# A change to a kernel

A Trainium2 kernel in Tile for eight cores. Each change is traced through the code before it is run; then its result is given, and at the end why.

## The inputs

From the reference program:

~~~python
kernel_name = 'mk_macaron_d1_jaxref_r4_d8c627'
~~~

The reference program's inputs, by name, type and shape, before any split over the cores:

~~~text
L0_attn_resid: bfloat16 [4, 1024, 512]
L0_attn_norm_w: bfloat16 [512]
L0_attn_W_skip: bfloat16 [512, 1024]
L0_attn_W_in: bfloat16 [512, 1024]
L0_attn_conv_w: bfloat16 [4, 1, 1024]
L0_attn_conv_b: bfloat16 [1024]
L0_attn_W_delta_1: bfloat16 [1024, 128]
L0_attn_W_delta_2: bfloat16 [128, 1024]
L0_attn_b_delta_2: bfloat16 [1024]
L0_attn_W_B: bfloat16 [1024, 16]
L0_attn_W_C: bfloat16 [1024, 16]
L0_attn_A_log: bfloat16 [1024, 16]
L0_attn_W_D: bfloat16 [1024]
L0_attn_W_out: bfloat16 [1024, 512]
L0_ffn_W_up: bfloat16 [2048, 512]
L0_ffn_W_gate: bfloat16 [2048, 512]
L0_ffn_W_down: bfloat16 [512, 2048]
~~~

## The kernel

This version passes the check below. Lines that stand in the diff are not repeated here, as marked.

~~~python
import numpy as np
import concourse.bass as bass
from concourse import mybir
bf = mybir.dt.bfloat16
f32 = mybir.dt.float32
A = mybir.AluOpType
AF = mybir.ActivationFunctionType
AX = mybir.AxisListType
RG = [list(range(8))]
AB = ("core_a", "core_b")
ABH = ("core_a", "core_b", "hbm")
# ... lines 12 to 17 stand in the diff
        "L0_attn_W_skip": (None, "hbm"),
        "L0_attn_W_in": (None, "hbm"),
        "L0_attn_conv_w": (None, None, "hbm"),
        "L0_attn_conv_b": ("hbm",),
        "L0_attn_W_delta_1": ("hbm", None),
        "L0_attn_W_delta_2": (None, "hbm"),
        "L0_attn_b_delta_2": ("hbm",),
        "L0_attn_W_B": ("hbm", None),
        "L0_attn_W_C": ("hbm", None),
        "L0_attn_A_log": ("hbm", None),
        "L0_attn_W_D": ("hbm",),
        "L0_attn_W_out": ("hbm", None),
        "L0_ffn_W_up": (ABH, None),
        "L0_ffn_W_gate": (ABH, None),
        "L0_ffn_W_down": (None, ABH),
    }
def kernel(tc, ins, outs):
    nc = tc.nc
    V, G, S, P = nc.vector, nc.gpsimd, nc.scalar, nc.tensor
    out = outs[0]
    sb = tc.sbuf_pool(name="const", bufs=1)
    with (
        tc.sbuf_pool(name="const", bufs=1) as cp,
        tc.sbuf_pool(name="work", bufs=2) as wp,
        tc.sbuf_pool(name="hp", bufs=3) as hp,
        tc.psum_pool(name="ps", bufs=4) as ps,
        tc.psum_pool(name="psb", bufs=3) as psb,
        tc.psum_pool(name="psy", bufs=1) as psy,
    ):
        def allgather(dst, src):
            with tc.collective(replica_groups=RG, shared_outs=[dst], sems=1) as cc:
                inc = cc.remote_dma_broadcast_einops(
                    dst, src, remote_sem=cc.sems[0], repeat="R p f -> S p R f")
                cc.wait_inc(cc.sems[0], inc, acquire=[dst])
        ta = wp.tile([128, 8, 512], bf, name="ta", tag="rv", bufs=2)
        tb = wp.tile([128, 8, 512], bf, name="tb", tag="rv", bufs=2)
        tq1 = wp.tile([128, 2048], bf, name="tq1", tag="dB", bufs=4)
        tq2 = wp.tile([128, 2048], bf, name="tq2", tag="dB", bufs=4)
        wu = ta[:, 0:2, :]
        wg = ta[:, 2:4, :]
        wd = ta[:, 4:6, :].rearrange("p a (b e) -> p (a b) e", e=256)
        junk = ta[:, 6:8, :].rearrange("p a d -> p (a d)")
        nc.sync.dma_start(out=wu, in_=ins["L0_ffn_W_up"].rearrange("(a p) d -> p a d", p=128))
        nc.scalar.dma_start(out=wg, in_=ins["L0_ffn_W_gate"].rearrange("(a p) d -> p a d", p=128))
        nc.sync.dma_start(out=wd, in_=ins["L0_ffn_W_down"].rearrange("(a p) e -> p a e", p=128))
        par_sp = nc.sync.partition_id() % 2
        xs = []
        resid = ins["L0_attn_resid"]
        for c, (st, L) in enumerate(CHUNKS):
            T = L // 2
            xc = cp.tile([128, 512], bf, name=f"x{c}")
            nc.sync.dma_start(
                out=xc[:], in_=resid[0, st:st + L, :].rearrange("(j t) d -> j t d", j=2)[bass.ds(par_sp, 1), :, :].rearrange("j t d -> (j t) d"))
            xs.append(xc)
        par_v = nc.vector.partition_id() % 2
        pb_v = (nc.vector.partition_id() // 2) * 2
        ident = cp.tile([128, 128], bf, name="ident")
        idn = nc.inline_tensor(np.eye(128, dtype=np.float32))
        nc.gpsimd.dma_start(out=ident[:], in_=idn[:])
        ones = cp.tile([128, 128], f32, name="ones")
        G.memset(ones[:], 1.0)
        negh = cp.tile([128, 1], f32, name="negh")
        G.memset(negh[:], -0.5)
        stats = cp.tile([128, 3], f32, name="stats")
        V.tensor_reduce(out=stats[:, 0:1], in_=wu.rearrange("p a d -> p (a d)"), op=A.add, axis=AX.X, apply_absolute_value=True)
        S.activation(junk, wg.rearrange("p a d -> p (a d)"), AF.Abs, accum_out=stats[:, 1:2])
        V.tensor_reduce(out=stats[:, 2:3], in_=wd.rearrange("p a d -> p (a d)"), op=A.add, axis=AX.X, apply_absolute_value=True)
        stall = cp.tile([128, 8, 3], f32, name="stall")
        allgather(stall[:], stats[:])
        raws = []
        for iw, (w, na, nb) in enumerate(((wu, 2, 4), (wg, 2, 4), (wd, 4, 2))):
            pt = ps.tile([128, 1024], bf, name="pt", tag="w")
            for b_ in range(nb):
                for a_ in range(na):
                    k_ = b_ * na + a_ if iw == 2 else a_ * nb + b_
                    P.transpose(pt[:, k_ * 128:(k_ + 1) * 128], w[:, a_, b_ * 128:(b_ + 1) * 128], ident[:])
            raw = tb[:, iw * 2:iw * 2 + 2, :].rearrange("p a d -> p (a d)")
            S.copy(raw, pt[:])
            raws.append(raw)
        pst = ps.tile([128, 24], f32, name="pst", tag="w")
        P.matmul(pst[:], ones[:], stall[:].rearrange("p r k -> p (r k)"), start=True, stop=True)
        tot = cp.tile([128, 3], f32, name="tot")
        V.tensor_reduce(out=tot[:], in_=pst[:].rearrange("p (r k) -> p k r", k=3), op=A.add, axis=AX.X)
        scl = cp.tile([128, 3], f32, name="scl")
        V.tensor_scalar(out=scl[:], in0=tot[:], scalar1=1.0 / (2048 * 512), scalar2=1e-8, op0=A.mult, op1=A.add)
        thr = cp.tile([128, 3], f32, name="thr")
        V.tensor_scalar(out=thr[:], in0=scl[:], scalar1=0.5, scalar2=None, op0=A.mult)
        nthr = cp.tile([128, 3], f32, name="nthr")
        V.tensor_scalar(out=nthr[:], in0=scl[:], scalar1=-0.5, scalar2=None, op0=A.mult)
        fs = cp.tile([128, 1], f32, name="fs")
        V.tensor_scalar(out=fs[:], in0=scl[:, 0:1], scalar1=scl[:, 1:2], scalar2=0.25, op0=A.mult, op1=A.mult)
        V.tensor_scalar(out=fs[:], in0=fs[:], scalar1=scl[:, 2:3], scalar2=None, op0=A.mult)
        q1 = tq1[:]
        q2 = tq2[:, 0:1024]
        wq1 = cp.tile([128, 2, 8, 1024], bf, name="wq1")
        wq2 = cp.tile([128, 8, 1024], bf, name="wq2")
        def quant(dst, src, tmp, k):
            V.tensor_scalar(out=tmp, in0=src, scalar1=nthr[:, k:k + 1], scalar2=None, op0=A.is_lt)
            V.scalar_tensor_tensor(out=dst, in0=src, scalar=thr[:, k:k + 1], in1=tmp, op0=A.is_gt, op1=A.subtract)
        for a_ in range(2):
            for k in range(2):
                quant(q1[:, a_ * 1024 + k * 512:a_ * 1024 + (k + 1) * 512], raws[k][:, a_ * 512:(a_ + 1) * 512],
                      (junk, tq2[:, 1024:2048])[k][:, a_ * 512:(a_ + 1) * 512], k)
            allgather(wq1[:, a_, :, :], q1[:, a_ * 1024:(a_ + 1) * 1024])
        quant(q2, raws[2], tb[:, 6:8, :].rearrange("p a d -> p (a d)"), 2)
        allgather(wq2[:], q2)
        vrow = wp.tile([8, 512], bf, name="vrow", tag="th")
        nc.scalar.dma_start(out=vrow[0:4, :], in_=ins["L0_attn_conv_w"].rearrange("k o e -> k (o e)"))
        nc.scalar.dma_start(out=vrow[4:5, :], in_=ins["L0_attn_conv_b"][:].unsqueeze(0))
        nc.scalar.dma_start(out=vrow[5:6, :], in_=ins["L0_attn_b_delta_2"][:].unsqueeze(0))
        nc.scalar.dma_start(out=vrow[6:7, :], in_=ins["L0_attn_W_D"][:].unsqueeze(0))
        nc.scalar.dma_start(out=vrow[7:8, :], in_=ins["L0_attn_norm_w"][:].unsqueeze(0))
        win = cp.tile([128, 4, 512], bf, name="win")
        wsk = cp.tile([128, 4, 512], bf, name="wsk")
        w1 = cp.tile([128, 4, 128], bf, name="w1")
        w2 = cp.tile([128, 512], bf, name="w2")
        wbc = cp.tile([128, 4, 32], bf, name="wbc")
        alog = cp.tile([128, 4, 16], bf, name="alog")
        wout = cp.tile([128, 4, 512], bf, name="wout")
        cbm = cp.tile([128, 512], bf, name="cbm")
        G.memset(cbm[:], 0.0)
        nc.scalar.dma_start(out=win[:], in_=ins["L0_attn_W_in"].rearrange("(a p) e -> p a e", p=128))
        nc.scalar.dma_start(out=wsk[:], in_=ins["L0_attn_W_skip"].rearrange("(a p) e -> p a e", p=128))
        nc.scalar.dma_start(out=w1[:], in_=ins["L0_attn_W_delta_1"].rearrange("(a p) e -> p a e", p=128))
        nc.scalar.dma_start(out=w2[:], in_=ins["L0_attn_W_delta_2"][:, :])
        nc.scalar.dma_start(out=wbc[:, :, 0:16], in_=ins["L0_attn_W_B"].rearrange("(a p) e -> p a e", p=128))
        nc.scalar.dma_start(out=wbc[:, :, 16:32], in_=ins["L0_attn_W_C"].rearrange("(a p) e -> p a e", p=128))
        nc.scalar.dma_start(out=alog[:], in_=ins["L0_attn_A_log"].rearrange("(a p) e -> p a e", p=128))
        nc.scalar.dma_start(out=wout[:], in_=ins["L0_attn_W_out"].rearrange("(a p) e -> p a e", p=128))
        nc.scalar.dma_start(out=cbm[0:1, :], in_=ins["L0_attn_conv_b"][:].unsqueeze(0))
        pv = ps.tile([128, 4, 8], bf, name="pv", tag="w")
        for a_ in range(4):
            P.transpose(pv[:, a_, :], vrow[:, a_ * 128:(a_ + 1) * 128], ident[0:8, 0:8])
        vt = cp.tile([128, 4, 8], f32, name="vt")
        V.tensor_copy(vt[:], pv[:])
        wD = cp.tile([128, 4], f32, name="wD")
        G.tensor_scalar(out=wD[:], in0=vt[:, :, 6], scalar1=0.5, scalar2=None, op0=A.mult)
        for a_ in range(4):
            G.tensor_scalar(out=win[:, a_, :], in0=win[:, a_, :], scalar1=vt[:, a_, 7:8], scalar2=None, op0=A.mult)
            G.tensor_scalar(out=wsk[:, a_, :], in0=wsk[:, a_, :], scalar1=vt[:, a_, 7:8], scalar2=None, op0=A.mult)
        G.tensor_scalar(out=w1[:], in0=w1[:], scalar1=0.5, scalar2=None, op0=A.mult)
        G.tensor_scalar(out=wbc[:, :, 0:16], in0=wbc[:, :, 0:16], scalar1=0.5, scalar2=None, op0=A.mult)
        G.tensor_scalar(out=wbc[:, :, 16:32], in0=wbc[:, :, 16:32], scalar1=0.25, scalar2=None, op0=A.mult)
        A3 = cp.tile([128, 4, 16], f32, name="A3")
        S.activation(A3[:], alog[:], AF.Exp)
        V.tensor_scalar(out=A3[:], in0=A3[:], scalar1=-1.0, scalar2=None, op0=A.mult)
        dgw = cp.tile([128, 4, 4, 128], bf, name="dgw")
        dgD = cp.tile([128, 4, 128], bf, name="dgD")
        for et in range(NE):
            for k in range(4):
                V.tensor_scalar(out=dgw[:, et, k, :], in0=ident[:], scalar1=vt[:, et, k:k + 1], scalar2=None, op0=A.mult)
            V.tensor_scalar(out=dgD[:, et, :], in0=ident[:], scalar1=wD[:, et:et + 1], scalar2=None, op0=A.mult)
        onesb = cp.tile([128, 256], bf, name="onesb")
        G.memset(onesb[:], 1.0)
        bcp = cp.tile([128, 2, 128], bf, name="bcp")
        G.memset(bcp[:], 0.0)
        NA = 4
        abuf = []
        for i in range(NA):
            at = cp.tile([128, 2, 256], f32, name=f"a{i}")
            G.memset(at[:], 0.0)
            abuf.append(at)
# ... lines 180 to 251 stand in the diff
            else:
                V.tensor_copy(xp[:, :, 0:4], state[c - 1]["xp"][:, :, L:L + 4])
            cs["xp"] = xp
            V.tensor_copy(
                xp[:, :, 4:L + 4].rearrange("p k (j t) -> p j k t", j=2),
                rv[:, bass.ds(pb_v, 2), :].rearrange("p j (k t) -> p j k t", k=4))
            yield
        def stB(c):
            st, L = CHUNKS[c]
            cs = state[c]
            xp = cs["xp"]
# ... lines 263 to 285 stand in the diff
            for et in range(NE):
                P.matmul(p1[:, 0:256], w1[:, et, :], xi[:, et, :], start=(et == 0), stop=(et == 3))
# ... lines 288 to 293 stand in the diff
            for h2 in range(2):
                pk = ps.tile([128, 2, L], f32, name="pk", tag="w")
                for e2 in range(2):
# ... lines 297 to 338 stand in the diff
                if c == 0:
                    for n in range(NS):
                        V.tensor_scalar(out=dB[j][:, n, :], in0=ident[:], scalar1=bcp[:, j, n:n + 1], scalar2=None, op0=A.mult)
                else:
# ... lines 343 to 406 stand in the diff
            yg = cs["yg"]
            rr = []
            for j in range(2):
                s3 = wp.tile([128, 512], bf, name="s3", tag="s3")
# ... lines 411 to 420 stand in the diff
            for j in range(2):
                V.tensor_tensor(out=tz[:, j:j + 1, :], in0=rr[j][:, bass.ds(pb_v, 1), :], in1=rr[j][:, bass.ds(pb_v + 1, 1), :], op=A.add)
            V.tensor_tensor(out=x2[:].unsqueeze(1), in0=cs["xy"][:].unsqueeze(1), in1=tz[:, bass.ds(par_v, 1), :], op=A.add)
            o = wp.tile([128, 512], bf, name="o", tag="o", bufs=1)
            yield from ffn(x2, o)
            r4 = wp.tile([128, 8, 512], bf, name="r4", tag="rv", bufs=2)
            allgather(r4[:], o[:])
# ... lines 428 to 458 stand in the diff
~~~

## The check

Each version is built for the chip and then run in the instruction-level simulator with its race detector on. The run must end, and the outputs must be finite and agree with the reference within bounds. A version can fail by a data race, a semaphore race, a deadlock, NaN or inf, wrong values, a read of memory that it has not written, or a refusal by the build. The simulator fills memory that was never written with NaN and refuses most reads of bytes that still belong to an earlier tile. Tile gives a tile its slot at its first write; tiles of one tag take their slots in the order in which the code first writes them, while other ready work may be reordered; a deadlock over slots is found when the kernel is built. The race detector takes semaphore waits and drains, with what follows from them, as order. Queue order serves between TensorE's matmuls and transposes, except in the row-tile case below; on another engine it does not order a compute instruction's write after an earlier compute instruction's read, whatever the distance. It also counts as data races, when nothing orders them, two engines on one PSUM bank and 32-partition quadrant, reads included; two matmuls from different row tiles of one tiling mode into one bank and quadrant; and two Pool instructions in which different Q7 cores both read or both write the same 16 partitions, the cores being counted from each operand's start partition. A wait on an engine's compute instruction covers its earlier compute instructions. Most reads of SBUF or PSUM bytes last written under another tensor's name are refused, padding included.

## Change 1, to the kernel above

~~~diff
--- before.py
+++ after.py
@@ -12,6 +12,7 @@
 CHUNKS = [(0, 256), (256, 256), (512, 256), (768, 256)]
 NE = 4
 NS = 16
+HID = 1
 def input_shard_spec():
     return {
         "L0_attn_resid": (AB, None, None),
@@ -180,72 +181,81 @@
         hst = cp.tile([128, 4, 16], bf, name="hst")
         sgu = cp.tile([128, 1], f32, name="sgu")
         V.tensor_scalar(out=sgu[:], in0=scl[:, 0:1], scalar1=0.5, scalar2=None, op0=A.mult)
-        def ln_stats(x, tag):
+        def norm(x, xn):
             bs = wp.tile([128, 6], f32, name="bs", tag="bs")
             V.bn_stats(bs[:], x)
             mv = wp.tile([128, 2], f32, name="mv", tag="mv")
             V.bn_aggr(mv[:], bs[:])
-            ve = wp.tile([128, 1], f32, name="ve", tag="ve")
-            G.tensor_scalar(out=ve[:], in0=mv[:, 1:2], scalar1=1e-5, scalar2=None, op0=A.add)
             r = wp.tile([128, 1], f32, name="r", tag="r")
-            G.tensor_tensor(out=r[:], in0=ve[:], in1=negh[:], op=A.pow)
+            V.tensor_scalar(out=r[:], in0=mv[:, 1:2], scalar1=1e-5, scalar2=-0.5, op0=A.add, op1=A.pow)
+            V.tensor_scalar(out=xn, in0=x, scalar1=mv[:, 0:1], scalar2=r[:], op0=A.subtract, op1=A.mult)
             return mv, r
         def transposed(xn, dst):
             pt = ps.tile([128, 4, 128], bf, name="ptx", tag="w")
             for k in range(4):
                 P.transpose(pt[:, k, :], xn[:, k * 128:(k + 1) * 128], ident[:])
+            yield
             S.copy(dst, pt[:].rearrange("p k t -> p (k t)"))
+            yield
         def ffn(x, res):
-            mv, r = ln_stats(x[:], "f")
             xn = wp.tile([128, 512], bf, name="xn", tag="xn")
-            V.tensor_scalar(out=xn[:], in0=x[:], scalar1=mv[:, 0:1], scalar2=r[:], op0=A.subtract, op1=A.mult)
+            norm(x[:], xn[:])
+            yield
             xT = wp.tile([128, 512], bf, name="xT", tag="xT")
-            transposed(xn, xT[:])
-            yield
-            hid = wp.tile([128, 16, 128], bf, name="hid", tag="hid", bufs=1)
-            for g in range(4):
-                pu = ps.tile([128, 512], f32, name="pu", tag="w")
-                pg = ps.tile([128, 512], f32, name="pg", tag="w")
-                for off, pp in ((0, pu), (512, pg)):
-                    for i in range(4):
-                        mt = g * 4 + i
-                        for dk in range(4):
-                            c0 = off + dk * 128
-                            P.matmul(pp[:, i * 128:(i + 1) * 128], wq1[:, mt // 8, mt % 8, c0:c0 + 128], xT[:, dk * 128:(dk + 1) * 128], start=(dk == 0), stop=(dk == 3))
-                th = wp.tile([128, 512], bf, name="th", tag="th")
-                S.activation(th[:], pu[:], AF.Tanh, scale=sgu[:])
+            yield from transposed(xn, xT[:])
+            hid = wp.tile([128, 16, 128], bf, name="hid", tag="hid", bufs=HID)
+            def mm(g, off, pp):
+                for i in range(4):
+                    mt = g * 4 + i
+                    for dk in range(4):
+                        c0 = off + dk * 128
+                        P.matmul(pp[:, i * 128:(i + 1) * 128], wq1[:, mt // 8, mt % 8, c0:c0 + 128], xT[:, dk * 128:(dk + 1) * 128], start=(dk == 0), stop=(dk == 3))
+            def combine(g, th, pu, pg):
                 vv = wp.tile([128, 512], bf, name="vv", tag="vv")
                 V.scalar_tensor_tensor(out=vv[:], in0=th[:], scalar=1.0, in1=pu[:], op0=A.add, op1=A.mult)
                 V.tensor_tensor(out=hid[:, g * 4:(g + 1) * 4, :].rearrange("p m t -> p (m t)"), in0=vv[:], in1=pg[:], op=A.mult)
-                yield
+            prev = None
+            for g in range(4):
+                pu = ps.tile([128, 512], f32, name="pu", tag="w")
+                mm(g, 0, pu)
+                if prev:
+                    combine(*prev)
+                yield
+                th = wp.tile([128, 512], bf, name="th", tag="th")
+                S.activation(th[:], pu[:], AF.Tanh, scale=sgu[:])
+                pg = ps.tile([128, 512], f32, name="pg", tag="w")
+                mm(g, 512, pg)
+                yield
+                prev = (g, th, pu, pg)
+            combine(*prev)
             pd = ps.tile([128, 512], f32, name="pd", tag="w")
             for mt in range(16):
                 P.matmul(pd[:], hid[:, mt, :], wq2[:, mt % 8, (mt // 8) * 512:(mt // 8 + 1) * 512], start=(mt == 0), stop=(mt == 15))
+                if mt % 4 == 3:
+                    yield
             V.scalar_tensor_tensor(out=res[:], in0=pd[:], scalar=fs[:], in1=x[:], op0=A.mult, op1=A.add)
-            yield
         state = {}
         def stA(c):
             st, L = CHUNKS[c]
             cs = state.setdefault(c, {})
             x1 = wp.tile([128, 512], f32, name="x1", tag="x1", bufs=4)
             yield from ffn(xs[c], x1)
-            mv, r1 = ln_stats(x1[:], "m")
-            q_ = wp.tile([128, 1], f32, name="q_", tag="q_")
-            G.tensor_tensor(out=q_[:], in0=r1[:], in1=r1[:], op=A.mult)
-            G.tensor_scalar(out=q_[:], in0=q_[:], scalar1=mv[:, 1:2], scalar2=1e-5, op0=A.mult, op1=A.add)
-            r2 = wp.tile([128, 1], f32, name="r2", tag="r2")
-            G.tensor_tensor(out=r2[:], in0=q_[:], in1=negh[:], op=A.pow)
             ln = wp.tile([128, 512], bf, name="ln", tag="ln", bufs=1)
-            V.tensor_scalar(out=ln[:], in0=x1[:], scalar1=mv[:, 0:1], scalar2=r1[:], op0=A.subtract, op1=A.mult)
+            mv, r1 = norm(x1[:], ln[:])
+            q_ = wp.tile([128, 2], f32, name="q_", tag="q_")
+            V.tensor_scalar(out=q_[:, 0:1], in0=mv[:, 1:2], scalar1=r1[:], scalar2=r1[:], op0=A.mult, op1=A.mult)
+            V.tensor_scalar(out=q_[:, 1:2], in0=q_[:, 0:1], scalar1=1e-5, scalar2=-0.5, op0=A.add, op1=A.pow)
             xr = wp.tile([128, 512], bf, name="xr", tag="xn")
-            V.tensor_scalar(out=xr[:], in0=ln[:], scalar1=r2[:], scalar2=None, op0=A.mult)
-            xy = x1
-            G.tensor_tensor(out=xy[:], in0=x1[:], in1=ln[:], op=A.add)
-            cs["xy"] = xy
+            V.tensor_scalar(out=xr[:], in0=ln[:], scalar1=q_[:, 1:2], scalar2=None, op0=A.mult)
+            G.tensor_tensor(out=x1[:], in0=x1[:], in1=ln[:], op=A.add)
+            cs["xy"] = x1
+            yield
             s1 = wp.tile([128, 512], bf, name="s1", tag="s1")
-            transposed(xr, s1[:])
+            yield from transposed(xr, s1[:])
             rv = wp.tile([128, 8, 512], bf, name="rv", tag="rv", bufs=2)
             allgather(rv[:], s1[:])
+            yield
+            yield
             xp = wp.tile([128, 4, L + 4], bf, name="xp", tag="xp")
             if c == 0:
                 V.memset(xp[:, :, 0:4], 0.0)
@@ -263,23 +273,36 @@
             xi = wp.tile([128, 4, L], bf, name="xi", tag="xi")
             sk = wp.tile([128, 4, L], bf, name="sk", tag="sk")
             cs["sk"], cs["xi"] = sk, xi
-            for et in range(NE):
+            def silu2(dst, pp, name):
+                fl = pp[:].rearrange("p a l -> p (a l)")
+                th = wp.tile([128, 512], bf, name=name, tag="th")
+                S.activation(th[:], fl, AF.Tanh, scale=0.5)
+                yield
+                V.scalar_tensor_tensor(out=dst.rearrange("p a l -> p (a l)"), in0=th[:], scalar=1.0, in1=fl, op0=A.add, op1=A.mult)
+            def inproj(et):
                 px = ps.tile([128, L + 4], f32, name="px", tag="w")
                 for dk in range(4):
                     P.matmul(px[:], win[:, dk, et * 128:(et + 1) * 128], xp[:, dk, :], start=(dk == 0), stop=(dk == 3))
-                xe = wp.tile([128, L + 4], bf, name="xe", tag="xe")
-                S.copy(xe[:], px[:])
-                if et % 2 == 0:
-                    pc = ps.tile([128, 2, L], f32, name="pc", tag="w")
+                return px
+            def conv(et, pc, xe):
                 o = pc[:, et % 2, :]
                 P.matmul(o, cbm[:, et * 128:(et + 1) * 128], onesb[:, 0:L], start=True, stop=False)
                 for k in range(4):
                     P.matmul(o, dgw[:, et, k, :], xe[:, k + 1:k + 1 + L], start=False, stop=(k == 3))
+            px, pend, pc = inproj(0), None, None
+            yield
+            for et in range(NE):
+                xe = wp.tile([128, L + 4], bf, name="xe", tag="xe")
+                S.copy(xe[:], px[:])
+                if et + 1 < NE:
+                    px = inproj(et + 1)
+                yield
+                if et % 2 == 0:
+                    pc = ps.tile([128, 2, L], f32, name="pc", tag="w")
+                conv(et, pc, xe)
                 if et % 2 == 1:
-                    th = wp.tile([128, 512], bf, name="thc", tag="th")
-                    fl = pc[:].rearrange("p a l -> p (a l)")
-                    S.activation(th[:], fl, AF.Tanh, scale=0.5)
-                    V.scalar_tensor_tensor(out=xi[:, et - 1:et + 1, :].rearrange("p a l -> p (a l)"), in0=th[:], scalar=1.0, in1=fl, op0=A.add, op1=A.mult)
+                    yield
+                    yield from silu2(xi[:, et - 1:et + 1, :], pc, "thc")
             yield
             s2 = wp.tile([128, 320], bf, name="s2", tag="s2")
             p1 = ps.tile([128, 320], f32, name="p1", tag="w")
@@ -288,6 +311,7 @@
             for j in range(2):
                 for et in range(NE):
                     P.matmul(p1[:, 256 + j * 32:288 + j * 32], xi[:, et, j * 128:(j + 1) * 128], wbc[:, et, :], start=(et == 0), stop=(et == 3))
+            yield
             S.copy(s2[:], p1[:])
             r2v = wp.tile([128, 8, 320], bf, name="r2v", tag="rv", bufs=2)
             allgather(r2v[:], s2[:])
@@ -297,42 +321,24 @@
                     et = h2 * 2 + e2
                     for dk in range(4):
                         P.matmul(pk[:, e2, :], wsk[:, dk, et * 128:(et + 1) * 128], xp[:, dk, 4:], start=(dk == 0), stop=(dk == 3))
-                th = wp.tile([128, 512], bf, name="thk", tag="th")
-                fl = pk[:].rearrange("p a l -> p (a l)")
-                S.activation(th[:], fl, AF.Tanh, scale=0.5)
-                V.scalar_tensor_tensor(out=sk[:, h2 * 2:h2 * 2 + 2, :].rearrange("p a l -> p (a l)"), in0=th[:], scalar=1.0, in1=fl, op0=A.add, op1=A.mult)
-            yield
-            pair = r2v[:, bass.ds(pb_v, 2), :]
+                yield
+                yield from silu2(sk[:, h2 * 2:h2 * 2 + 2, :], pk, "thk")
+            yield
             d1 = wp.tile([128, 256], bf, name="d1", tag="d1")
             V.tensor_tensor(out=d1[:].unsqueeze(1), in0=r2v[:, bass.ds(pb_v, 1), 0:256], in1=r2v[:, bass.ds(pb_v + 1, 1), 0:256], op=A.add)
             V.tensor_tensor(out=bcp[:, :, 0:32].unsqueeze(1), in0=r2v[:, bass.ds(pb_v, 1), 256:320].rearrange("p r (j n) -> p r j n", j=2),
                             in1=r2v[:, bass.ds(pb_v + 1, 1), 256:320].rearrange("p r (j n) -> p r j n", j=2), op=A.add)
-            sa = wp.tile([128, 4, L], f32, name="sa", tag="sa", bufs=1)
-            dl = wp.tile([128, 4, L], f32, name="dl", tag="dl")
+            yield
+            pzs = []
             for h2 in range(2):
                 pz = ps.tile([128, 2, L], f32, name="pz", tag="w")
                 for e2 in range(2):
                     et = h2 * 2 + e2
                     P.matmul(pz[:, e2, :], w2[:, et * 128:(et + 1) * 128], d1[:], start=True, stop=True)
-                for e2 in range(2):
-                    et = h2 * 2 + e2
-                    S.activation(sa[:, et, :], pz[:, e2, :], AF.Abs, bias=vt[:, et, 5:6])
-                    S.activation(dl[:, et, :], pz[:, e2, :], AF.Relu, bias=vt[:, et, 5:6])
-            S.activation(sa[:], sa[:], AF.Exp, scale=-1.0)
-            S.activation(sa[:], sa[:], AF.Ln, bias=1.0)
-            E_ = V if c == 0 else G
-            E_.tensor_tensor(out=dl[:], in0=dl[:], in1=sa[:], op=A.add)
-            u = wp.tile([128, 4, L], bf, name="u", tag="u", bufs=1)
-            E_.tensor_tensor(out=u[:], in0=dl[:], in1=xi[:], op=A.mult)
-            cs["dl"] = dl
-            yield
-            uT = wp.tile([128, 2, 512], bf, name="uT", tag="uT")
-            pt = ps.tile([128, 2, 512], bf, name="ptu", tag="w")
-            for j in range(2):
-                for et in range(NE):
-                    P.transpose(pt[:, j, et * 128:(et + 1) * 128], u[:, et, j * 128:(j + 1) * 128], ident[:])
-            S.copy(uT[:], pt[:])
-            cs["uT"] = uT
+                pzs.append(pz)
+            pct = ps.tile([128, 256], bf, name="pct", tag="w")
+            for j in range(2):
+                P.transpose(pct[:, j * 128:(j + 1) * 128], bcp[:, j, :], ident[:])
             dB = []
             for j in range(2):
                 dB.append(wp.tile([128, 16, 128], bf, name="dB", tag="dB", bufs=4))
@@ -343,64 +349,116 @@
                     G.tensor_tensor(out=dB[j][:], in0=ident[:].unsqueeze(1).broadcast_to([128, NS, 128]),
                                     in1=bcp[:, j, 0:NS].unsqueeze(2).broadcast_to([128, NS, 128]), op=A.mult)
             cs["dB"] = dB
-            pct = ps.tile([128, 256], bf, name="pct", tag="w")
-            for j in range(2):
-                P.transpose(pct[:, j * 128:(j + 1) * 128], bcp[:, j, :], ident[:])
+            yield
             ct = wp.tile([128, 256], bf, name="ct", tag="ct", bufs=1)
             S.copy(ct[:], pct[:])
+            sa = wp.tile([128, 4, L], f32, name="sa", tag="sa", bufs=1)
+            dl = wp.tile([128, 4, L], f32, name="dl", tag="dl")
+            for et in range(NE):
+                pz = pzs[et // 2]
+                S.activation(sa[:, et, :], pz[:, et % 2, :], AF.Abs, bias=vt[:, et, 5:6])
+                S.activation(dl[:, et, :], pz[:, et % 2, :], AF.Relu, bias=vt[:, et, 5:6])
+            yield
+            S.activation(sa[:], sa[:], AF.Exp, scale=-1.0)
+            S.activation(sa[:], sa[:], AF.Ln, bias=1.0)
             cr = []
-            for n2 in range(8):
+            def cmm(n2):
                 if n2 % 4 == 0:
                     cr.append(wp.tile([128, 8, L], bf, name="cr", tag="cr", bufs=4))
                 pr = ps.tile([128, 2, L], f32, name="pr", tag="w")
                 for k in range(2):
                     n = 16 + n2 * 2 + k
                     P.matmul(pr[:, k, :], ident[:, n:n + 1].broadcast_to([128, 128]), ct[:], start=True, stop=True)
+                return n2, pr
+            def cev(n2, pr):
                 S.copy(cr[n2 // 4][:, n2 % 4 * 2:n2 % 4 * 2 + 2, :], pr[:])
-            cs["cr"] = cr
+            pr = cmm(0)
+            yield
+            V.tensor_tensor(out=dl[:], in0=dl[:], in1=sa[:], op=A.add)
+            u = wp.tile([128, 4, L], bf, name="u", tag="u", bufs=1)
+            V.tensor_tensor(out=u[:], in0=dl[:], in1=xi[:], op=A.mult)
+            cs["dl"] = dl
+            cev(*pr)
+            pr = cmm(1)
+            yield
+            uT = wp.tile([128, 2, 512], bf, name="uT", tag="uT")
+            pt = ps.tile([128, 2, 512], bf, name="ptu", tag="w")
+            for j in range(2):
+                for et in range(NE):
+                    P.transpose(pt[:, j, et * 128:(et + 1) * 128], u[:, et, j * 128:(j + 1) * 128], ident[:])
+            cev(*pr)
+            pr = cmm(2)
             if c > 0:
                 e0 = wp.tile([128, 4, 16], f32, name="e0", tag="e0", bufs=1)
-                G.tensor_tensor(out=e0[:], in0=A3[:], in1=dl[:, :, 0:1].broadcast_to([128, 4, 16]), op=A.mult)
-                S.activation(e0[:], e0[:], AF.Exp)
+                V.tensor_tensor(out=e0[:], in0=A3[:], in1=dl[:, :, 0:1].broadcast_to([128, 4, 16]), op=A.mult)
                 cs["e0"] = e0
             yield
-        def scan(c):
-            st, L = CHUNKS[c]
+            S.copy(uT[:], pt[:])
+            cs["uT"] = uT
+            cs["cr"] = cr
+            for n2 in range(3, 8):
+                cev(*pr)
+                pr = cmm(n2)
+                if n2 == 3 and c > 0:
+                    S.activation(e0[:], e0[:], AF.Exp)
+                yield
+            cev(*pr)
+            yield
+        NCH = len(CHUNKS)
+        items = [(c, et, q, s) for c in range(NCH) for et in range(NE) for q in range(4) for s in range(2)]
+        live = {}
+        cur = {}
+        def prep(i):
+            c, et, q, s = items[i]
+            L = CHUNKS[c][1]
             cs = state[c]
-            dl, uT, dB, cr = cs["dl"], cs["uT"], cs["dB"], cs["cr"]
-            yg = wp.tile([128, 4, L], bf, name="yg", tag="yg", bufs=1)
-            ia = 0
-            for et in range(NE):
-                py = psy.tile([128, L], f32, name="py", tag="y")
-                P.matmul(py[:], dgD[:, et, :], cs["xi"][:, et, :], start=True, stop=False)
-                if c > 0:
-                    v0 = wp.tile([128, 16], bf, name="v0", tag="v0")
-                    G.tensor_tensor(out=v0[:], in0=cs["e0"][:, et, :], in1=hst[:, et, :], op=A.mult)
-                for q in range(4):
-                    h = hp.tile([128, 4, L], bf, name="h", tag="h")
-                    for s in range(2):
-                        n0 = q * 4 + s * 2
-                        ub = psb.tile([128, 2, L], f32, name="ub", tag="ub")
-                        for j in range(2):
-                            P.matmul(ub[:, :, j * 128:(j + 1) * 128], uT[:, j, et * 128:(et + 1) * 128], dB[j][:, n0:n0 + 2, :], start=True, stop=(j == 1 or c == 0))
-                            if j == 0 and c > 0:
-                                P.matmul(ub[:, :, 0:1], ident[:], v0[:, n0:n0 + 2].unsqueeze(2), start=False, stop=True)
-                        at = abuf[ia % NA]
-                        ia += 1
-                        for k in range(2):
-                            S.activation(at[:, k, 1:L], dl[:, et, 1:L], AF.Exp, scale=A3[:, et, n0 + k:n0 + k + 1])
-                        V.tensor_tensor_scan(h[:, s * 2:s * 2 + 2, :].rearrange("p n l -> p (n l)"), at[:].rearrange("p n l -> p (n l)"),
-                                             ub[:].rearrange("p n l -> p (n l)"), 0.0, op0=A.mult, op1=A.add)
-                    if c < len(CHUNKS) - 1:
-                        G.tensor_copy(hst[:, et, q * 4:q * 4 + 4].unsqueeze(2), h[:, :, L - 1:L])
-                    hc = hp.tile([128, 4, L], bf, name="hc", tag="hc")
-                    eng = V if q == 3 else G
-                    eng.tensor_tensor(out=hc[:], in0=h[:], in1=cr[q // 2][:, q % 2 * 4:q % 2 * 4 + 4, :], op=A.mult)
-                    for k in range(4):
-                        P.matmul(py[:], ident[:], hc[:, k, :], start=False, stop=(q == 3 and k == 3))
-                    yield
-                V.tensor_tensor(out=yg[:, et, :], in0=py[:], in1=cs["sk"][:, et, :], op=A.mult)
-            cs["yg"] = yg
+            if c > 0 and q == 0 and s == 0:
+                v0 = wp.tile([128, 16], bf, name="v0", tag="v0")
+                V.tensor_tensor(out=v0[:], in0=cs["e0"][:, et, :], in1=hst[:, et, :], op=A.mult)
+                cs["v0"] = v0
+            n0 = q * 4 + s * 2
+            ub = psb.tile([128, 2, L], f32, name="ub", tag="ub")
+            for j in range(2):
+                P.matmul(ub[:, :, j * 128:(j + 1) * 128], cs["uT"][:, j, et * 128:(et + 1) * 128], cs["dB"][j][:, n0:n0 + 2, :], start=True, stop=(j == 1 or c == 0))
+                if j == 0 and c > 0:
+                    P.matmul(ub[:, :, 0:1], ident[:], cs["v0"][:, n0:n0 + 2].unsqueeze(2), start=False, stop=True)
+            at = abuf[i % NA]
+            for k in range(2):
+                S.activation(at[:, k, 1:L], cs["dl"][:, et, 1:L], AF.Exp, scale=A3[:, et, n0 + k:n0 + k + 1])
+            live[i] = (at, ub)
+        def accum(i):
+            c, et, q, s = items[i]
+            cs = state[c]
+            L = CHUNKS[c][1]
+            if q == 0:
+                cs["py"] = psy.tile([128, L], f32, name="py", tag="y")
+                P.matmul(cs["py"][:], dgD[:, et, :], cs["xi"][:, et, :], start=True, stop=False)
+            hc = live.pop(("hc", i))
+            for k in range(4):
+                P.matmul(cs["py"][:], ident[:], hc[:, k, :], start=False, stop=(q == 3 and k == 3))
+        def gate(i):
+            c, et, q, s = items[i]
+            cs = state[c]
+            if et == 0:
+                cs["yg"] = wp.tile([128, 4, CHUNKS[c][1]], bf, name="yg", tag="yg", bufs=1)
+            V.tensor_tensor(out=cs["yg"][:, et, :], in0=cs["py"][:], in1=cs["sk"][:, et, :], op=A.mult)
+        def scan(i):
+            c, et, q, s = items[i]
+            cs = state[c]
+            L = CHUNKS[c][1]
+            at, ub = live.pop(i)
+            if s == 0:
+                cur["h"] = hp.tile([128, 4, L], bf, name="h", tag="h")
+            h = cur["h"]
+            V.tensor_tensor_scan(h[:, s * 2:s * 2 + 2, :].rearrange("p n l -> p (n l)"), at[:].rearrange("p n l -> p (n l)"),
+                                 ub[:].rearrange("p n l -> p (n l)"), 0.0, op0=A.mult, op1=A.add)
+            if s == 1:
+                if c < NCH - 1:
+                    S.copy(hst[:, et, q * 4:q * 4 + 4].unsqueeze(2), h[:, :, L - 1:L])
+                hc = hp.tile([128, 4, L], bf, name="hc", tag="hc")
+                eng = V if q == 3 else G
+                eng.tensor_tensor(out=hc[:], in0=h[:], in1=cs["cr"][q // 2][:, q % 2 * 4:q % 2 * 4 + 4, :], op=A.mult)
+                live[("hc", i)] = hc
         def post(c):
             st, L = CHUNKS[c]
             cs = state[c]
@@ -411,10 +469,13 @@
                 po = ps.tile([128, 512], f32, name="po", tag="w")
                 for et in range(NE):
                     P.matmul(po[:], yg[:, et, j * 128:(j + 1) * 128], wout[:, et, :], start=(et == 0), stop=(et == 3))
+                yield
                 S.activation(s3[:], po[:], AF.Copy, scale=0.5)
                 r3 = wp.tile([128, 8, 512], bf, name="r3", tag="rv", bufs=2)
                 allgather(r3[:], s3[:])
                 rr.append(r3)
+            yield
+            yield
             yield
             x2 = cs["xy"]
             tz = wp.tile([128, 2, 512], bf, name="tz", tag="tz", bufs=1)
@@ -428,31 +489,47 @@
             for b in range(4):
                 nc.sync.dma_start(out=out[b, st:st + L, :].rearrange("(j t) d -> t j d", j=2), in_=r4[:, 2 * b:2 * b + 2, :])
             yield
-        def drain(g):
-            for _ in g:
-                pass
-        NCH = len(CHUNKS)
-        A_N, B_N, POST_N = 7, 4, 8
-        def chain(*gs):
+        done = object()
+        def run(*gs):
+            gs = list(gs)
+            while gs:
+                gs = [g for g in gs if next(g, done) is not done]
+        def then(*gs):
             for g in gs:
                 yield from g
-        def weave(main, nmain, sides):
-            side, n, acc = chain(*[g for g, _ in sides]), sum(k for _, k in sides), 0.0
-            for _ in main:
-                acc += n / nmain
-                while acc >= 1.0:
-                    acc -= 1.0
-                    next(side, None)
-            drain(side)
-        drain(stA(0))
-        weave(stB(0), B_N, [(stA(1), A_N)])
-        for c in range(NCH):
-            sides = []
-            if c + 1 < NCH:
-                sides.append((stB(c + 1), B_N))
-            if c > 0:
-                sides.append((post(c - 1), POST_N))
-            if c + 2 < NCH:
-                sides.append((stA(c + 2), A_N))
-            weave(scan(c), 15, sides)
-        drain(post(NCH - 1))
+        E = mybir.EngineType
+        with tc.manual_schedule(engines={E.PE, E.Activation, E.DVE}):
+            run(stA(0))
+            run(stB(0), stA(1))
+            prep(0)
+            prep(1)
+            PER = 2 * 4 * NE
+            LAG = 2
+            streams = {}
+            for i, (c, et, q, s) in enumerate(items):
+                if i % PER == 0:
+                    if c + 1 < NCH:
+                        streams["B"] = stB(c + 1)
+                    if c + 2 < NCH:
+                        streams["A"] = stA(c + 2)
+                if i % PER == LAG + 1 and c > 0:
+                    streams["P"] = post(c - 1)
+                if i % PER == PER - 2 and i + 2 < len(items):
+                    run(*[streams[k] for k in ("A", "B") if k in streams])
+                if i + 2 < len(items):
+                    prep(i + 2)
+                scan(i)
+                k = i - LAG
+                if k >= 0 and items[k][3] == 1:
+                    accum(k)
+                if k >= 1 and items[k - 1][2:] == (3, 1):
+                    gate(k - 1)
+                for nm in ("B", "P", "A"):
+                    if nm in streams:
+                        next(streams[nm], None)
+            n = len(items)
+            accum(n - 1)
+            gate(n - 1)
+            if "P" in streams:
+                run(streams["P"])
+            run(post(NCH - 1))
~~~

### Trace

1. Hunks in order.
 - `HID = 1`: new constant, later `bufs=HID` for tag `hid`.
 - `norm` replaces `ln_stats`: rstd moves to DVE with `op1=A.pow`; tag `ve` goes.
 - `transposed` becomes a generator with two yields.
 - `ffn`: split into `mm` and `combine`, with `combine` one group late; `pd` matmuls yield every four.
 - `stA`: `q_` becomes [128, 2], the residual add is written into `x1`, extra yields.
 - `stB`: `silu2`, `inproj` one step ahead, `pz` pair held, `pct` moved up, `cmm`/`cev` pipelined; PSUM tag `w`, four slots.
 - Scan: `prep`/`scan`/`accum`/`gate` over 128 items; tags `ub` (3), `y` (1), `h`/`hc` (3), `v0` (2), `abuf` (4).
 - `post`: more yields.
 - Driver: `tc.manual_schedule(engines={E.PE, E.Activation, E.DVE})`, with streams B, P, A advanced one step per item, in that order.

2. `norm` operands. `mv[:, 1:2]` is written by `bn_aggr`, and `r` by the `tensor_scalar` with immediates 1e-5 and -0.5, before `xn` reads it. In `stA`, var·r·r goes to `q_[:, 0:1]`, then the pow to `q_[:, 1:2]`; `xr` reads column 1. Every byte read has a writer under its own name. The arithmetic matches the removed lines: (var·r² + 1e-5)^-0.5.

3. Are `ub` and `abuf` reused too early? At item i, `prep(i+2)` precedes `scan(i)`. Live `ub`: i, i+1, i+2, which is three. The slot of i+2 was that of i-1, read by `scan(i-1)`, already earlier on DVE. `abuf[(i+2) % 4]` was last read by `scan(i-2)`. No cycle there.

4. Does `py`, with one slot, close? Item 7 (et 0, q 3, s 1): `accum(7)` at i = 9, `gate(7)` at i = 10 through `items[k - 1][2:] == (3, 1)`. The next first write is `accum(9)` at i = 11. Across chunks: `gate(31)` at i = 34, `accum(33)` at i = 35. At the end `accum(127)` and `gate(127)` are explicit. `accum` reads `hc` two items after its creation, with three slots. This order holds.

5. Does `yg`, one slot, close? `post(0)` begins at i = 35, after `gate(31)` at 34. Its two groups of `po` matmuls are written at i = 35 and 36. The first write of the next `yg` is `gate(39)` at i = 42. That closes too.

6. `hst` against `v0`: `prep` of (c+1, et, 0, 0) reads `hst[:, et, :]`, last written by chunk c; `S.copy(hst...)` of chunk c+1 for that et comes later in the code, and Tile adds the cross-engine wait. `e0` is ready because B is finished by i % 32 == 30, before `prep`.

7. Can two `ffn` calls want `hid` at once with one slot? The first place where A and P coexist is c = 1: at i = 32 `streams["A"] = stA(3)`, at i = 35 `streams["P"] = post(0)`. Counting the yields of A, step n runs at i = 31 + n:
 - 1: norm. 2: transposes. 3: copy.
 - 4: g0 `pu`. 5: tanh and `pg`. 6: g1 and `combine(0)`, the first write of A's `hid` (i = 37).
 - 8 and 10: `combine(1)`, `combine(2)`. 11: last `pg`.
 - 12 (i = 43): `combine(3)`, `pd` mt 0–3. 13: mt 4–7. 14 (i = 45): mt 8–11. 15 (i = 46): mt 12–15. 16: DVE add.
 A's `hid` is therefore released only after PE matmuls written at i = 46.

8. The same count for P, step n at i = 34 + n:
 - 1 and 2: the two `po` groups. 3, 4, 5: the three yields. 6 (i = 40): `tz`, x2, `norm`.
 - 7: transposes. 8: copy. 9 (i = 43): `pu` g0. 10 (i = 44): tanh, `pg` g0.
 - 11 (i = 45): `mm(1, 0, pu)` and `combine(0)`, the first write of P's `hid`.
 Within an item the order is B, P, A. P's `combine(0)` on DVE at i = 45 so asks for the only slot, still held by A until i = 46.

9. Is that a mere wait, or a cycle? DVE keeps written order in the manual block, so everything after P's `V.tensor_tensor(out=hid[...])` is behind it. PE must reach A's mt 12–15 at i = 46. Before them on PE stands `prep(48)`, called at i = 46. Item 48 is 48 − 32 = 16, so et 2, q 0, s 0: the branch `if c > 0 and q == 0 and s == 0` holds. It writes `v0` with `V.tensor_tensor(out=v0[:], ...)` on DVE, behind the blocked `hid` write, and the PE matmul `P.matmul(ub[:, :, 0:1], ident[:], cs["v0"]...)` reads it.
 The chain is: DVE `hid` write of P → slot release → PE mt 12–15 of A → PE order behind the `v0` matmul → DVE `v0` → DVE order behind P's `hid` write. It closes on itself.

10. Could `v0` escape, being independent? Only if DVE or PE were reordered. Both are listed in `manual_schedule`, and the Trainium skill's TensorE page says its matmuls start and complete in program order; its only pull-ahead is for weight loads. The PSUM `w` slots give a second knot: `pu` g0 of P, `pd` of A, `pg` g0 and `pu` g1 are all live when `pg` g1 is written at i = 46, before A's mt 12–15, and `pu` g0 is freed only by P's blocked `combine(0)`.

11. Could an earlier point block? For c = 0 there is no P, and the opening `run(stB(0), stA(1))` holds one `ffn`. A's own `hid` at i = 37 follows `stA(2)`, finished before the `run` at i = 30. So i = 45 is the first overlap found.

12. Remaining: `pend` is unused. The `pow` on DVE and the [128, 1] scalar pairs share f32. Nothing there ranks above the cycle.

13. Weighing: the `hid` cycle follows from fixed written order on PE and DVE, does not depend on timing, and would be met while slots are allocated, before any value is computed. The forecast is a deadlock over the single `hid` slot, found at build.

Verdict before the run: it deadlocks (chance of passing: 4 in 100).

### Result

The version deadlocked.

~~~text
concourse.bass_interp.DeadlockException: Deadlock detected!
Tile hid_2140 (needed by I-2242, InstTensorTensor from kernel.py::216) is waiting for a slot of tag 'hid' (without tag= or offset=, a tile's tag is its name) of pool 'work' (bufs=1); all of that tag's slots are held by hid_1799.
If the tiles on a line above must be live at the same time, raise bufs= for their tag or give some of them another tag.
Core 0, ins I-2248, InstTensorTensor from kernel.py::417 deadlocked waiting for instruction I-2242, InstTensorTensor from kernel.py::216 to start in instruction I-2248
Core 0, ins I-2251, InstMatmult from kernel.py::424 deadlocked waiting for instruction I-2248, InstTensorTensor from kernel.py::417 to complete in instruction I-2251
Core 0, ins I-2252, InstMatmult from kernel.py::422 deadlocked waiting for instruction I-2251, InstMatmult from kernel.py::424 to start in instruction I-2252
Core 0, ins I-2256, InstTensorScalarPtr from kernel.py::453 deadlocked waiting for instruction I-2248, InstTensorTensor from kernel.py::417 to start in instruction I-2256
Core 0, ins I-2262, InstMatmult from kernel.py::212 deadlocked waiting for instruction I-2252, InstMatmult from kernel.py::422 to start in instruction I-2262
Core 0, ins I-2263, InstMatmult from kernel.py::212 deadlocked waiting for instruction I-2262, InstMatmult from kernel.py::212 to start in instruction I-2263
Core 0, ins I-2264, InstMatmult from kernel.py::212 deadlocked waiting for instruction I-2263, InstMatmult from kernel.py::212 to start in instruction I-2264
Core 0, ins I-2267, InstMatmult from kernel.py::212 deadlocked waiting for instruction I-2265, In
~~~

## Trying a fix

Step 9 found it: hid_2140 is P's tile, hid_1799 A's; I-2248 is item 48's v0, I-2251 its matmul. HID = 2 would overrun SBUF, so ffn calls take turns. The same slip: e0(2) is written at i = 53, e0(1) read at 54.

~~~diff
--- before.py
+++ after.py
@@ -198,5 +198,9 @@
             S.copy(dst, pt[:].rearrange("p k t -> p (k t)"))
             yield
+        busy = []
         def ffn(x, res):
+            while busy:
+                yield
+            busy.append(1)
             xn = wp.tile([128, 512], bf, name="xn", tag="xn")
             norm(x[:], xn[:])
@@ -235,4 +239,5 @@
                     yield
             V.scalar_tensor_tensor(out=res[:], in0=pd[:], scalar=fs[:], in1=x[:], op0=A.mult, op1=A.add)
+            busy.pop()
         state = {}
         def stA(c):
@@ -389,8 +394,4 @@
             cev(*pr)
             pr = cmm(2)
-            if c > 0:
-                e0 = wp.tile([128, 4, 16], f32, name="e0", tag="e0", bufs=1)
-                V.tensor_tensor(out=e0[:], in0=A3[:], in1=dl[:, :, 0:1].broadcast_to([128, 4, 16]), op=A.mult)
-                cs["e0"] = e0
             yield
             S.copy(uT[:], pt[:])
@@ -401,4 +402,7 @@
                 pr = cmm(n2)
                 if n2 == 3 and c > 0:
+                    e0 = wp.tile([128, 4, 16], f32, name="e0", tag="e0", bufs=1)
+                    V.tensor_tensor(out=e0[:], in0=A3[:], in1=dl[:, :, 0:1].broadcast_to([128, 4, 16]), op=A.mult)
+                    cs["e0"] = e0
                     S.activation(e0[:], e0[:], AF.Exp)
                 yield
~~~

A ends its ffn at i = 47, so P runs its own from 48 to 63 and ends at 64, before post(1) starts at 67. The e0 write moves to i = 54, behind the v0 read there. No space is added. Tag w still asks for a fifth slot at 49, 53 and 81, but each time a reader that needs no later matmul frees one. A miscount there or a hidden race is the remaining risk. Chance of passing: 72 in 100.

The patched version stopped with an error in the simulator.

~~~text
concourse.bass_interp.WorkerFailure: Worker process crashed during simulation: 1 (exit code 1), 2 (exit code 1), 3 (exit code 1), 4 (exit code 1), 5 (exit code 1), 6 (exit code 1), 7 (exit code 1), 8 (exit code 1)
Worker 1 raised NotImplementedError: DVE TensorScalarPtr wait:S[DVE_88]>=4 out=[dt.float32@r_309_set:[[1, 128], [1, 1]]] in=[dt.float32@mv_307_set+1:[[2, 128], [1, 1]], 0.00001, -0.5] op0=AluOpType.add reverse0=False op1=AluOpType.pow reverse1=False apply_transpose=False is_tensor_scalar_addr=False is_scalar_tensor_tensor=False is_tensor_tensor_scan=False negate_second_output=False  update:S[DVE_88]++1 layer=timed_kernel: pow has no VectorE implementation on trn2 (neuron-cc rejects it); use GpSimd
(The other workers' errors are in this exception's `raised`, and on stderr.)
~~~

### A second try, on top of the first

The first try's cause is not refuted. A slot deadlock is found when the kernel is built, and this run reached the simulator, so another fault that the first one hid now shows. The message says that pow has no VectorE implementation on trn2 and names GpSimd. Its r_309 and mv_307, with immediates 0.00001 and -0.5, belong to the V.tensor_scalar in norm, where the change replaced the G.tensor_tensor pow against negh. The same slip stands once more, in stA, where V.tensor_scalar writes q_[:, 1:2] with op1=A.pow. Both powers have to run on GpSimd. The add and the pow go back there, in the removed lines' instruction forms, the pow in place on r and on q_[:, 1:2], so no ve tile is needed. The rest of both chains stays on VectorE.

~~~diff
--- before.py
+++ after.py
@@ -188,5 +188,6 @@
             V.bn_aggr(mv[:], bs[:])
             r = wp.tile([128, 1], f32, name="r", tag="r")
-            V.tensor_scalar(out=r[:], in0=mv[:, 1:2], scalar1=1e-5, scalar2=-0.5, op0=A.add, op1=A.pow)
+            G.tensor_scalar(out=r[:], in0=mv[:, 1:2], scalar1=1e-5, scalar2=None, op0=A.add)
+            G.tensor_tensor(out=r[:], in0=r[:], in1=negh[:], op=A.pow)
             V.tensor_scalar(out=xn, in0=x, scalar1=mv[:, 0:1], scalar2=r[:], op0=A.subtract, op1=A.mult)
             return mv, r
@@ -250,5 +251,6 @@
             q_ = wp.tile([128, 2], f32, name="q_", tag="q_")
             V.tensor_scalar(out=q_[:, 0:1], in0=mv[:, 1:2], scalar1=r1[:], scalar2=r1[:], op0=A.mult, op1=A.mult)
-            V.tensor_scalar(out=q_[:, 1:2], in0=q_[:, 0:1], scalar1=1e-5, scalar2=-0.5, op0=A.add, op1=A.pow)
+            G.tensor_scalar(out=q_[:, 1:2], in0=q_[:, 0:1], scalar1=1e-5, scalar2=None, op0=A.add)
+            G.tensor_tensor(out=q_[:, 1:2], in0=q_[:, 1:2], in1=negh[:], op=A.pow)
             xr = wp.tile([128, 512], bf, name="xr", tag="xn")
             V.tensor_scalar(out=xr[:], in0=ln[:], scalar1=q_[:, 1:2], scalar2=None, op0=A.mult)
~~~

No pow is left on VectorE, and the passing kernel already ran pow as a tensor_tensor against negh on GpSimd. No tile is added. VectorE now waits on GpSimd inside norm and stA; in written order each GpSimd operation depends only on earlier work, so no cycle should arise. GpSimd lies outside the manual block and may be ordered otherwise, and races or wrong values in the later stages are still untested. Chance of passing: 77 in 100.

The patched version passed the check.

The last run bears out pow on GpSimd, and the whole patch passes; it was not run on a chip. It cures the fault: `busy` lets one `ffn` finish before another starts. It gives up the `ffn` overlap of `stA(3)` with `post(0)` and the move of both powers to DVE. The first try's list of places where tag `w` asks for a fifth slot leaves out item 36: B's `pc` and third `px`, P's second `po` and A's `pu` g0 hold all four when A's `pg` g0 is written. There too a slot comes free without a later matmul, by the `S.copy` of that `px` at item 37. No run tested the `e0` move alone, nor that `HID = 2` "would overrun SBUF".

## Why change 1 failed

The rule that decides the case is in the message: a tile waits at its first write until a slot of its tag is free. With PE and DVE held to written order by `manual_schedule`, such a wait closes on itself when the holder's last reader depends on work written behind it. Before the change, `weave` ran its sides through `chain`, one after another, so the two `ffn` calls never interleaved, and no manual block fixed the order.

A second fault showed once the build went through: trn2 has no VectorE implementation of pow. The removed lines had kept both powers on `G.tensor_tensor`.

On a chip. The build stops while the instructions are being ordered, so no program exists and nothing reaches a chip.

On a chip. The build stops while the instructions are being ordered, so no program exists and nothing reaches a chip.

The trace in hindsight. The forecast was right, and steps 7 to 9 decided it: the recounted items 37, 43, 45 and 46 hold, and the message shows the `hid` and `v0` links.

Step 10 is false in "`pu` g0 is freed only by P's blocked `combine(0)`", if that means the blocked write, and in listing `pu` g0 as live when `pg` g1 is written at i = 46. Its last read is the `vv` line, which precedes the blocked `hid` write. The four held `w` tiles there are `pd`, `pg` g0, `pu` g1 and B's second `pk`, written at item 45.

Step 12 passed over the fault that the first try's run showed: it names "the `pow` on DVE" and lets it stand, where trn2 has no such operation.

Also missed: `e0` has one slot, and by the count of yields its write in `stB(2)` at item 53 precedes `prep(56)`'s read of chunk 1's at item 54, a second cycle on DVE. No run showed it, since the first try had already moved that write. The patched version writes `e0` one step later, behind that read.

To carry over. When generators that share a tag with fewer slots than they may hold tiles at once are interleaved under a fixed engine order, count each one's yields to find first write and last read. If a second first write on one engine precedes, in written order, what the holder's last reader depends on, the wait becomes a cycle. And when a change moves an operation to another engine, check that the engine has it: a build fault can hide that one.
